# A change to a kernel

A Trainium2 kernel in raw Bass for eight cores. Each change is traced through the code before it is run; then its result is given, and at the end why.

## The inputs

From the reference program:

~~~python
kernel_name = 'mk_adaln_d1_jaxref_2048_7e5292'
~~~

The reference program's inputs, by name, type and shape, before any split over the cores:

~~~text
L0_attn_x: float32 [8, 2048, 2048]
L0_attn_Wq: float32 [2048, 2048]
L0_attn_Wk: float32 [2048, 512]
L0_attn_Wv: float32 [2048, 512]
L0_attn_Wo: float32 [2048, 2048]
L0_ffn_gate_w: float32 [2048, 6144]
L0_ffn_up_w: float32 [2048, 6144]
L0_ffn_down_w: float32 [6144, 2048]
L0_ffn_gate_scale: float32 [6144]
L0_ffn_up_scale: float32 [6144]
L0_ffn_down_scale: float32 [2048]
L0_c: float32 [8, 2048]
L0_wmod: float32 [2048, 12288]
~~~

## The kernel

This version passes the check below. Parts that the changes do not touch are left out, as marked.

~~~python
import math
from contextlib import ExitStack
import numpy as np
import concourse.bass as bass
import concourse.mybir as mybir
from concourse.bass_utils import run_bass_kernel_spmd
F32 = mybir.dt.float32
BF16 = mybir.dt.bfloat16
F8 = mybir.dt.float8e4
AF = mybir.ActivationFunctionType
ALU = mybir.AluOpType
AX = mybir.AxisListType
D = 2048
T = 2048
NK = 16
H, HK, HD = 16, 4, 128
I = 6144
NM = 48
EPS = 1e-5
QSCALE = 1.0 / math.sqrt(HD)
BIG = 1e30
SA, CA, GA_, SB, CB, GB_ = range(6)
_CACHE = {}
MODS = [(v, s) for s in range(4) for v in (SB, CB)]
MOD_STEP = [0, 1, 2, 3, 4, 5, 7, 8]
WB_SEQ = [["wv"] + [("m",) + MODS[i] for i in range(6)] + ["wq2"]
          + [("m", GA_, s) for s in range(4)],
          ["wk", "wq1"] + [("m",) + MODS[i] for i in (6, 7)] + ["wq3"]]
def attention_plan():
    plan = [[] for _ in range(262)]
    def put(tiles, first, slots):
        n = 16 * len(tiles)
        for i in range(n):
            sl = plan[first + i * slots // n]
            tile, kc = tiles[i // 16], i % 16
            if sl and sl[-1][0] == tile:
                sl[-1][2] = kc + 1
            else:
                sl.append([tile, kc, kc + 1])
    for j in range(15):
        tiles = [("q", j + 1, r) for r in range(4)]
        if j in MOD_STEP:
            tiles.append(("m",) + MODS[MOD_STEP.index(j)])
        if j == 12:
            tiles.insert(2, ("m", GA_, 0))
        if j == 13:
            tiles.insert(1, ("m", GA_, 1))
        if j == 14:
            tiles.insert(0, ("m", GA_, 2))
        put(tiles, 16 * j, 16)
    put([("m", GA_, 3)] + [("wo", t) for t in range(4)], 240, 20)
    return plan
PLAN = attention_plan()
HEAD = ([("k", tt, kh) for tt in range(2) for kh in range(4)]
        + [("v", tc) for tc in range(8, 16)]
        + [("k", tt, kh) for tt in range(2, 4) for kh in range(4)])
SA_BEHIND = {("k", 0, 3): 0, ("k", 1, 1): 1, ("k", 1, 3): 2, ("v", 9): 3,
             ("v", 11): 4, ("v", 14): 5, ("k", 2, 1): 6, ("k", 3, 1): 7}
def dense_order():
    order = [("m", CA, s) for s in range(4)]
    order += [("v", tc) for tc in range(8)]
    for tile in HEAD:
        order.append(tile)
        if tile in SA_BEHIND:
            order.append(("sa", SA_BEHIND[tile]))
    order += [("b", 0), ("b", 1)]
    order += [("q", 0, r) for r in range(4)]
    for sl in PLAN:
        order += [tile for tile, lo, hi in sl if hi == 16]
    order += [("wo", t) for t in range(4, 64)]
    return order
ORDER = dense_order()
IDX = {key: i for i, key in enumerate(ORDER)}
LN1 = [(b, dc) for b in range(4) for dc in range(16)]
LN2_WO = {w0 + i: (16 * b + 2 * i, 16 * b + 2 * i + 2)
          for b, w0 in enumerate((19, 35, 51)) for i in range(8)}
LN2_FF = {2 + i: (48 + 2 * i, 50 + 2 * i) for i in range(8)}
FF_MOD = {52: 0, 62: 1, 72: 2, 82: 3}
DN_LAG = [6 * tc // 8 for tc in range(8)]
NSL = 262
def pos(b):
    return (b + 2) % 4
def key_blocks(qc):
    return min(qc + 1, 5)
def build():
    nc = bass.Bass("TRN2", target_bir_lowering=False)
    stack = ExitStack()
    def dram(name, shape, dtype, kind):
        return nc.dram_tensor(name, shape, dtype, kind=kind).ap()
    xin = dram("x", [T, D], F32, "ExternalInput")
    wq = dram("wq", [D, H * HD], F32, "ExternalInput")
    wk = dram("wk", [D, HK * HD], F32, "ExternalInput")
    wv = dram("wv", [D, HK * HD], F32, "ExternalInput")
# ... lines 94 to 106 left out
    BASE, LIMIT = 16640, 229344
    def sb(name, shape, dtype, off):
        size = int(np.prod(shape[1:])) * mybir.dt.size(dtype)
        assert off % 32 == 0 and off + size <= LIMIT, (name, off, size)
        return nc.alloc_sbuf_tensor_at(name, shape, dtype, offset=off)
    O_S = BASE
    id_bf = sb("id_bf", [128, 128], BF16, O_S)
# ... lines 114 to 117 left out
    gsus = sb("gsus", [128, 96], F32, O_S + 1664)
    modc = sb("modc", [128, 4, 16], F32, O_S + 2048)
    bn = sb("bn", [128, 2, 24], F32, O_S + 2304)
    mv = sb("mv", [128, 32, 2], F32, O_S + 2496)
    vare = sb("vare", [128, 32], F32, O_S + 2752)
    sd = sb("sd", [128, 32], F32, O_S + 2880)
# ... lines 124 to 127 left out
    junk = sb("junk", [128, 2, 128], F32, O_S + 3232)
    bias = sb("bias", [128, 2, 4], F32, O_S + 4256)
    O_C = O_S + 4608
    csib = sb("csib", [128, 16, 128], BF16, O_C)
    wot = sb("wot", [128, 2, 512], F32, O_C)
    O_H = O_C + 4096
    h = sb("h", [128, 4, 16, 512], BF16, O_H)
    wos = sb("wos", [128, 4, 16, 512], BF16, O_H)
    fuse = sb("fuse", [128, NM, 1024], BF16, O_H)
    O_A = O_H + 65536
    at = sb("at", [128, 4, 16, 512], BF16, O_A)
    O_K = O_A + 65536
    k_fm = [sb("k_fm%d" % g, [128, T], BF16, off) for g, off in
            enumerate((O_A + 45056, O_A + 61440, O_K + 4096, O_K + 12288))]
    v_two = [sb("v_two0", [128, 2, 8192], BF16, O_A + 12288),
             sb("v_two1", [128, 2, 4096], BF16, O_K)]
    gu8 = sb("gu8", [128, 2, 2, 16, 512], F8, O_A + 32768)
    ga_b = sb("ga_b", [128, D], F32, O_K)
    gb_b = sb("gb_b", [128, D], F32, O_K)
    ds_b = sb("ds_b", [128, 4, 512], F32, O_K + 8192)
    yx = sb("yx", [128, 2, 512], F32, O_K + 8192)
    yt = sb("yt", [128, 2, 512], F32, O_K + 12288)
    O_B = O_K + 16384
    wb = sb("wb", [128, 2, 16, 512], BF16, O_B)
    x1c = [sb("x1c%d" % i, [128, D], F32, off) for i, off in
           enumerate((O_B + 16384, O_B + 24576, O_K + 8192))]
    ws = sb("ws", [128, 16, 512], BF16, O_B + 16384)
    O_Q = O_B + 32768
    q_fm = sb("q_fm", [128, 2, 4, 512], BF16, O_Q)
    s_p = sb("s_p", [128, 3, 640], BF16, O_Q + 8192)
    s_pt = sb("s_pt", [128, 2, 5, 4, 128], BF16, O_Q + 12032)
    h2st = sb("h2st", [128, 3, 512], BF16, O_Q + 16384)
    sy = sb("sy", [128, 2, 512], BF16, O_Q + 19456)
    h2b = [sb("h2b0", [128, 16, 512], BF16, O_B),
           sb("h2b1", [128, 16, 512], BF16, O_Q)]
    wa = [sb("wa%d" % i, [128, 16, 512], BF16, off) for i, off in
          enumerate((O_Q, O_H + 49152, O_H + 32768, O_K))]
    sah = sb("sah", [128, 2, 16, 256], BF16, O_Q)
    xs = [sb("xs%d" % i, [128, D], F32, O_A + 16384 * i + 4096) for i in range(2)]
    wq0 = [sb("wq0%d" % i, [128, 8, 512], BF16, O_A + 16384 * i + 4096)
           for i in range(2)]
    xh_at = [O_A + 16384 * (2 + i // 3) + 4096 * (i % 3) for i in range(6)]
    xh_at += [O_A, O_A + 16384]
    xh1 = [sb("xh1%d" % i, [128, D], BF16, xh_at[i]) for i in range(8)]
    sarep = sb("sarep", [128, 16, 128], BF16, O_A + 32768 + 4096)
    xh2 = [sb("xh2%d" % b, [128, 4, D], BF16, off) for b, off in
           enumerate((O_Q, O_A + 32768, O_A + 49152, O_A))]
    d8 = [sb("d8%d" % i, [128, 8, 512], F8, O_B + 16384 + 4096 * i)
          for i in range(4)]
    d8.append(sb("d84", [128, 8, 512], F8, O_C))
    d8 += [sb("d8%d" % i, [128, 8, 512], F8, O_A + 49152 + 4096 * (i - 5))
           for i in range(5, 8)]
    PSf = nc.alloc_psum_tensor("PSf", [128, 4096], F32)
    def bank(i, w=512):
        return PSf[:, 512 * i:512 * i + w]
    def sem(name):
        return stack.enter_context(nc.semaphore(name))
    d_c = sem("d_c")
    d_k = sem("d_k")
    d_m = sem("d_m")
    d_x = [sem("d_x%d" % i) for i in range(2)]
    d_wa = [sem("d_wa%d" % i) for i in range(4)]
    d_sah = [sem("d_sah%d" % i) for i in range(2)]
    d_wq0 = sem("d_wq0")
    d_wb = [sem("d_wb%d" % i) for i in range(2)]
    d_wo = [sem("d_wo%d" % i) for i in range(4)]
    d_ws = sem("d_ws")
    d_xr = [sem("d_xr%d" % i) for i in range(3)]
    d_x1 = [sem("d_x1%d" % i) for i in range(3)]
    d_gu = [sem("d_gu%d" % i) for i in range(2)]
    d_d8 = [sem("d_d8%d" % i) for i in range(8)]
    d_ds = sem("d_ds")
    d_hs = [sem("d_hs%d" % i) for i in range(3)]
    d_h2 = [sem("d_h2%d" % i) for i in range(2)]
    d_yx = [sem("d_yx%d" % i) for i in range(2)]
    d_y = [sem("d_y%d" % i) for i in range(2)]
# ... lines 204 to 208 left out
    ln_rs = sem("ln_rs")
    ln_xh = sem("ln_xh")
    ln_mm = sem("ln_mm")
    ln_ea = sem("ln_ea")
# ... lines 213 to 215 left out
    mod_c = sem("mod_c")
    sa_rep = sem("sa_rep")
    bias_c = sem("bias_c")
    hs_d = sem("hs_d")
    kb_d = sem("kb_d")
    kb_p = sem("kb_p")
    dt_mm = sem("dt_mm")
    dt_fr = [sem("dt_fr%d" % i) for i in range(2)]
    at_qk = sem("at_qk")
# ... lines 225 to 244 left out
    def slab(w, c0, n=512):
        return w[:, c0:c0 + n].rearrange("(c p) n -> p c n", p=128)
    def done(*tile):
        return IDX[tile] + 1
    def landed(*what):
        key = what[0] if len(what) == 1 else what
        for slot in range(2):
            if key in WB_SEQ[slot]:
                return slot, 16 * (WB_SEQ[slot].index(key) + 1)
    def x1_landed(e):
        e.wait_ge(d_x1[0], 96)
        e.wait_ge(d_x1[1], 80)
        e.wait_ge(d_x1[2], 80)
    def sync_program(e):
        e.dma_start(cvec[:, :], c_p).then_inc(d_c, 16)
        e.dma_start(gsus[:, :], gu_p).then_inc(d_c, 16)
        for n in range(16):
            if n >= 2:
                e.wait_ge(ln_xh, n - 1)
            e.dma_start(xs[n % 2][:, :],
                        xin[n * 128:(n + 1) * 128, :]).then_inc(d_x[n % 2], 16)
        def load_x(tc):
            e.dma_start(x1c[tc % 3][:, :], xin[tc * 128:(tc + 1) * 128, :]
                        ).then_inc(d_xr[tc % 3], 16)
        def store_h2(i):
            e.wait_ge(l2_ev, i + 1)
            i -= 32
            e.dma_start(h2s[:, i // 16, i % 16, :],
                        h2st[:, i % 3, :]).then_inc(d_hs[i % 3], 16)
        e.wait_ge(dt_mm, done("q", 15, 3))
        load_x(0)
        load_x(1)
        e.wait_ge(at_av, 64)
        load_x(2)
        for w in range(64):
            tc = w // 4
            if w % 4 == 3:
                e.wait_ge(wo_x1, w + 1)
                e.dma_start(x1s[tc * 128:(tc + 1) * 128, :],
                            x1c[tc % 3][:, :]).then_inc(d_x1[tc % 3], 16)
                if 1 <= tc and tc + 2 < 16:
                    e.wait_ge(d_x1[(tc - 1) % 3], 16 * ((tc - 1) // 3 + 1))
                    e.wait_ge(ln_xh, 16 + tc)
                    load_x(tc + 2)
            if w in LN2_WO:
# ... lines 290 to 294 left out
        x1_landed(e)
        e.wait_ge(ln_xh, 32)
        for s in range(4):
            e.dma_start(ds_b[:, s, :], ds_p[:, s * 512:(s + 1) * 512]
# ... lines 299 to 307 left out
            def load_yx(t):
                g = 32 * f + t
                s, tok = t // 8, f * 1024 + t % 8 * 128
                if g >= 2:
                    e.wait_ge(dn_y, g - 1)
                e.dma_start(yx[:, g % 2, :],
                            x1s[tok:tok + 128, s * 512:(s + 1) * 512]
                            ).then_inc(d_yx[g % 2], 16)
# ... lines 316 to 327 left out
    def gpsimd_program(e):
        e.dma_start(id_bf[:, :], ident).then_inc(d_k, 16)
        e.dma_start(s_mask[:, :, :], mask).then_inc(d_m, 16)
        def load_ca(s):
            e.dma_start(wa[s][:, :, :], slab(wmod, CA * D + s * 512)
                        ).then_inc(d_wa[s], 16)
        def load_sa(i):
            if i < 2:
                e.wait_ge(dt_mm, done("m", CA, 0))
            else:
                e.wait_ge(dt_mm, done("sa", i - 2))
            e.dma_start(sah[:, i % 2, :, :], slab(wmod, SA * D + i * 256, 256)
                        ).then_inc(d_sah[i % 2], 16)
        def load_wb(slot, w, c0):
            e.dma_start(wb[:, slot, :, :], slab(w, c0)).then_inc(d_wb[slot], 16)
        def load_mod(v, s):
            load_wb(landed("m", v, s)[0], wmod, v * D + s * 512)
        for s in range(4):
            load_ca(s)
        load_wb(0, wv, 0)
        load_wb(1, wk, 0)
        for i in range(5):
            load_sa(i)
        e.wait_ge(ln_xh, 16)
        for i in range(2):
            e.dma_start(wq0[i][:, :, :], wq[1024 * i:1024 * (i + 1), 0:512]
                        .rearrange("(c p) n -> p c n", p=128)).then_inc(d_wq0, 16)
        for i in range(5, 8):
            load_sa(i)
        e.wait_ge(bias_c, 2)
        load_mod(*MODS[0])
        load_wb(1, wq, 512)
        for g in range(1, 4):
            e.tensor_scalar(k_fm[g][:, :], k_fm[g][:, :], bias[:, 1, g:g + 1], None,
                            ALU.add).then_inc(kb_p, 1)
        for i in range(1, 3):
            e.wait_ge(dt_mm, done("m", *MODS[i - 1]))
            load_mod(*MODS[i])
        for i in range(3, 6):
            e.wait_ge(dt_mm, done("m", *MODS[i - 1]))
            load_mod(*MODS[i])
        e.wait_ge(dt_mm, done("m", *MODS[5]))
        load_wb(0, wq, 1024)
        e.wait_ge(dt_mm, done("q", 7, 3))
        load_mod(*MODS[6])
        e.wait_ge(dt_mm, done("m", *MODS[6]))
        load_mod(*MODS[7])
        e.wait_ge(dt_mm, done("m", *MODS[7]))
        load_wb(1, wq, 1536)
        for s in range(4):
            if s == 0:
                e.wait_ge(dt_mm, done("q", 11, 3))
            else:
                e.wait_ge(dt_mm, done("m", GA_, s - 1))
            load_mod(GA_, s)
            e.wait_ge(dt_mm, done("q", 12 + s, 3))
            e.dma_start(wos[:, s, :, :], slab(wo, s * 512)).then_inc(d_wo[s], 16)
        def load_gu(n):
            p = n % 12
            e.dma_start(gu8[:, n % 2, 0, :, :], slab(gw, p * 512)).then_inc(
                d_gu[n % 2], 16)
            e.dma_start(gu8[:, n % 2, 1, :, :], slab(uw, p * 512)).then_inc(
                d_gu[n % 2], 16)
        def load_d8(n):
            s, pc = n % 24 // 6, n % 6
            o = n - 8
            if o >= 0:
                if o % 6 == 5:
                    e.wait_ge(dn_mm, 8 * (o // 6 + 1))
                else:
                    e.wait_ge(dn_pc, 5 * (o // 6) + o % 6 + 1)
            e.dma_start(d8[n % 8][:, :, :],
                        dw[pc * 1024:(pc + 1) * 1024, s * 512:(s + 1) * 512]
                        .rearrange("(c p) n -> p c n", p=128)).then_inc(
                            d_d8[n % 8], 16)
        def load_gb(s):
            e.dma_start(ws[:, :, :], slab(wmod, GB_ * D + s * 512)).then_inc(d_ws, 16)
# ... lines 405 to 408 left out
        for p in range(2, 12):
            e.wait_ge(gu_mm, 8 * (p - 1))
            load_gu(p)
            if p == 6:
                x1_landed(e)
                e.wait_ge(ln_xh, 32)
                load_gb(0)
            if p in (8, 9, 10):
# ... lines 417 to 434 left out
    def tensor_program(e):
        def four(dst, chunks, dc):
            for c in range(4):
                mm = e.transpose(dst.bitcast(BF16)[:, c * 128:(c + 1) * 128],
                                 chunks[c][:, dc * 128:(dc + 1) * 128], id_bf[:, :])
            return mm
        def ln1_tile(L):
            b, dc = LN1[L]
            if dc == 0:
                e.wait_ge(ln_xh, 4 * (b + 1))
            if L >= 4:
                e.wait_ge(ln_ea if L % 2 == 0 else ln_ed, L // 2 - 1)
            k = b % 2 * 4
            four(bank(L % 4), xh1[k:k + 4], dc).then_inc(ln_mm, 1)
        def ln2_tile(i, base):
            b, dc = i // 16, i % 16
            if dc == 0:
                e.wait_ge(ln_xh, 20 + 4 * b)
            if i >= 4:
                e.wait_ge(l2_ev, i - 3)
            four(bank(base + i % 4), [xh2[b][:, c, :] for c in range(4)], dc
                 ).then_inc(l2_mm, 1)
        def dense(tile, lo=0, hi=16):
            t = IDX[tile]
            out = bank(6 + t % 2)
# ... lines 460 to 497 left out
            elif tile[0] == "k":
                tt, kh = tile[1:]
                if tile == ("k", 0, 0):
                    e.wait_ge(d_wb[1], 16)
                for kc in range(16):
                    mm = e.matmul(out, wb[:, 1, kc, kh * 128:(kh + 1) * 128],
                                  h[:, tt, kc, :],
                                  start=(kc == 0), stop=(kc == 15))
            elif tile[0] == "q":
                j, r = tile[1:]
                g, tt = j // 4, j % 4
                if lo == 0 and r == 0:
                    if j == 0:
                        e.wait_ge(d_wq0, 32)
                    if g == 0:
                        e.wait_ge(hs_d, 16 * (tt + 1))
                    elif tt == 0:
                        slot, count = landed("wq%d" % g)
                        e.wait_ge(d_wb[slot], count)
                for kc in range(lo, hi):
                    w = wq0[kc // 8][:, kc % 8, :] if g == 0 else wb[:, g % 2, kc, :]
                    mm = e.matmul(out, w[:, r * 128:(r + 1) * 128], h[:, tt, kc, :],
                                  start=(kc == 0), stop=(kc == 15))
            else:
                tc, s = tile[1] // 4, tile[1] % 4
                if lo == 0 and tc == 0:
                    e.wait_ge(d_wo[s], 16)
                if lo == 0 and s == 0:
                    e.wait_ge(at_ae, 49 + tc)
                for kc in range(lo, hi):
                    mm = e.matmul(out, at[:, pos(tc // 4), kc,
                                          tc % 4 * 128:(tc % 4 + 1) * 128],
                                  wos[:, s, kc, :],
                                  start=(kc == 0), stop=(kc == 15))
            if hi == 16:
                mm.then_inc(dt_mm, 1)
        e.wait_ge(d_k, 16)
        e.wait_ge(c_rep, 1)
        dense(("m", CA, 0))
        for s in range(1, 4):
            dense(("m", CA, s))
            for L in range(8 if s == 1 else 4):
                ln1_tile(L if s == 1 else 4 * s + L)
        for tc in range(8):
            dense(("v", tc))
            if tc < 4:
                for L in range(16 + 4 * tc, 20 + 4 * tc):
                    ln1_tile(L)
        for tile in HEAD:
            dense(tile)
            if tile in SA_BEHIND:
                dense(("sa", SA_BEHIND[tile]))
            if tile[:2] == ("k", 1):
                for L in range(32 + 4 * tile[2], 36 + 4 * tile[2]):
                    ln1_tile(L)
            if tile[0] == "v" and tile[1] < 12:
                for L in range(16 + 4 * tile[1], 20 + 4 * tile[1]):
                    ln1_tile(L)
        e.wait_ge(sa_rep, 1)
        for i in range(2):
            dense(("b", i))
        for r in range(4):
            dense(("q", 0, r))
        for m in range(NSL):
            todo = PLAN[m]
            if m < 256:
                j, r = m // 16, m % 4
                g, qc = j // 4, m // 4 % 16
                if m % 16 < 4:
                    q = IDX["q", j, r]
                    e.wait_ge(dt_fr[q % 2], q // 2 + 1)
                if m == 0:
                    e.wait_ge(kb_d, 1)
                    e.wait_ge(d_m, 16)
                    e.wait_ge(ln_ea, 32)
                    e.wait_ge(ln_ed, 32)
                elif m % 64 == 0:
                    e.wait_ge(kb_p, g)
# ... lines 576 to 582 left out
                e.matmul(PSf[:, o:o + 128 * n], ql,
                         k_fm[g][:, c0 * 128:(c0 + n) * 128],
                         start=True, stop=False, skip_group_check=True)
                if nb == 5:
                    e.matmul(PSf[:, o + 512:o + 640], ql,
                             k_fm[g][:, qc * 128:(qc + 1) * 128],
                             start=True, stop=False, skip_group_check=True)
                    e.matmul(PSf[:, o:o + 128], id_bf[:, :], s_mask[:, 0, :],
# ... lines 591 to 595 left out
            if todo:
                dense(*todo[0])
            if 2 <= m < 258:
                it = m - 2
# ... lines 600 to 608 left out
            for part in todo[1:]:
                dense(*part)
            if m >= 6 and (m - 6) % 4 == 0 and m - 6 < 256:
                k = (m - 6) // 4
                g, qc = k // 16, k % 16
# ... lines 614 to 630 left out
        for f in range(2):
# ... lines 632 to 673 left out
            for rnd in range(24 + DN_LAG[7]):
                for tc in range(8):
# ... lines 676 to 680 left out
                    if tc == 0:
                        e.wait_ge(d_d8[g % 8], 16 * (g // 8 + 1))
                    if tc == 0 and n == 0:
                        e.wait_ge(gu_fu, 96 * (f + 1))
                        e.wait_ge(gb_ok, 4)
                    q = 8 * (4 * f + s) + tc
                    if pc == 0 and q >= 8:
                        e.wait_ge(dn_ev, q - 7)
                    for mi in range(8):
# ... lines 690 to 698 left out
    def vector_program(e):
        own = [0]
        def mark(ins):
            own[0] += 1
            ins.then_inc(dv, 1)
        def settle():
            e.wait_ge(dv, own[0])
        def spread(n):
            settle()
            mark(e.bn_aggr(mv[:, n, :], bn[:, n % 2, :]))
            settle()
            e.tensor_scalar(vare[:, n:n + 1], mv[:, n, 1:2], EPS, None,
                            ALU.add).then_inc(ln_var, 1)
        def stats(n, tile):
            for i in range(4):
                mark(e.bn_stats(bn[:, n % 2, 6 * i:6 * i + 6],
                                tile[:, 512 * i:512 * (i + 1)]))
            spread(n)
        def inverse(n):
            e.wait_ge(ln_sd, n + 1)
            mark(e.reciprocal(rstd[:, n:n + 1], sd[:, n:n + 1]))
            settle()
        def ln1_chunk(n):
            if n < 16:
                e.wait_ge(d_x[n % 2], 16 * (n // 2 + 1))
                stats(n, xs[n % 2])
        def ln1_normal(n):
            inverse(n)
            if n in (8, 12):
                e.wait_ge(ln_mm, 16 if n == 8 else 32)
            e.tensor_scalar(xh1[n % 8][:, :], xs[n % 2][:, :], mv[:, n, 0:1],
                            rstd[:, n:n + 1], ALU.subtract,
                            ALU.mult).then_inc(ln_xh, 1)
        def ln1_evict(L):
            b, dc = LN1[L]
            e.wait_ge(ln_mm, L + 1)
            e.tensor_scalar(h[:, b, dc, :], bank(L % 4).bitcast(BF16)[:, 0:512],
                            modc[:, 1, dc:dc + 1], None, ALU.mult
                            ).then_inc(ln_ed, 1)
        def diagonals(t, dst, n):
            e.wait_ge(dt_mm, t + 1)
            eye = id_bf[:, :].unsqueeze(1).broadcast_to([128, 2, 128])
            for i in range(n // 2):
                settle()
                mark(e.tensor_tensor(
                    junk[:, :, :], bank(6 + t % 2)[:, i * 256:(i + 1) * 256]
                    .rearrange("p (a b) -> p a b", a=2), eye, ALU.mult))
                settle()
                ins = e.tensor_reduce(dst[:, 2 * i:2 * i + 2], junk[:, :, :], AX.X,
                                      ALU.add)
                if i < n // 2 - 1:
                    mark(ins)
            ins.then_inc(dt_fr[t % 2], 1)
            e.wait_ge(dt_fr[t % 2], t // 2 + 1)
        def mod_columns(t, v, s):
            row = {SA: 0, CA: 1, SB: 2, CB: 3}[v]
            dst = modc[:, row, 4 * s:4 * s + 4]
            diagonals(t, dst, 4)
            if v in (CA, CB):
                e.tensor_scalar(dst, dst, 1.0, None, ALU.add).then_inc(mod_c, 1)
        def replicate(dst, src, sig):
            for kc in range(16):
                ins = e.tensor_scalar(dst[:, kc, :], id_bf[:, :], 0.0,
                                      src[:, kc:kc + 1], ALU.mult, ALU.add)
            ins.then_inc(sig, 1)
        e.wait_ge(c_sil, 1)
        e.wait_ge(d_c, 32)
        e.wait_ge(d_k, 16)
        replicate(csib, csil, c_rep)
        ln1_chunk(0)
        for n in range(4):
            ln1_chunk(n + 1)
            ln1_normal(n)
        for s in range(2):
            mod_columns(IDX["m", CA, s], CA, s)
        e.wait_ge(mod_c, 2)
        for L in range(1, 8, 2):
            ln1_evict(L)
        for n in range(4, 8):
            ln1_chunk(n + 1)
            ln1_normal(n)
        for s in range(2, 4):
            mod_columns(IDX["m", CA, s], CA, s)
            e.wait_ge(mod_c, 1 + s)
            for L in range(4 * s + 1, 4 * s + 4, 2):
                ln1_evict(L)
        for L in range(17, 32, 2):
            ln1_evict(L)
        for n in range(8, 16):
            ln1_chunk(n + 1)
            ln1_normal(n)
        def sa_columns(i):
            diagonals(IDX["sa", i], modc[:, 0, 2 * i:2 * i + 2], 2)
        for tile in HEAD:
            if tile in SA_BEHIND:
                sa_columns(SA_BEHIND[tile])
            if tile[:2] == ("k", 1):
                for L in range(33 + 4 * tile[2], 36 + 4 * tile[2], 2):
                    ln1_evict(L)
            if tile[0] == "v" and tile[1] < 12:
                for L in range(17 + 4 * tile[1], 20 + 4 * tile[1], 2):
                    ln1_evict(L)
        replicate(sarep, modc[:, 0, :], sa_rep)
        def shift(b, dc):
            e.tensor_scalar(h[:, b, dc, :], h[:, b, dc, :], modc[:, 0, dc:dc + 1],
                            None, ALU.add).then_inc(hs_d, 1)
        for dc in range(16):
            shift(0, dc)
        for i in range(2):
            diagonals(IDX["b", i], bias[:, i, :], 4)
            e.sem_inc(bias_c, 1)
        e.tensor_scalar(k_fm[0][:, :], k_fm[0][:, :], bias[:, 1, 0:1], None,
                        ALU.add).then_inc(kb_d, 1)
        def q_evict(j, r):
            t = IDX["q", j, r]
            e.wait_ge(dt_mm, t + 1)
            e.tensor_scalar(q_fm[:, j % 2, r, :], bank(6 + t % 2), -QSCALE, None,
                            ALU.mult).then_inc(dt_fr[t % 2], 1)
        def gate_row(dst, src, sg):
            settle()
            mark(e.tensor_scalar(sg, src, 0.0, 2.0, ALU.is_ge, ALU.mult))
            settle()
            return e.scalar_tensor_tensor(dst, sg, 1.0, src, ALU.subtract, ALU.mult)
        def ga_evict(t, s):
            e.wait_ge(dt_mm, t + 1)
            dst = ga_b[:, s * 512:(s + 1) * 512]
            for half in range(2):
                part = dst[:, 256 * half:256 * (half + 1)]
# ... lines 827 to 832 left out
                else:
                    ins.then_inc(dt_fr[t % 2], 1)
                    e.wait_ge(dt_fr[t % 2], t // 2 + 1)
                mark(e.tensor_scalar(part, part, 0.25, None, ALU.max))
                settle()
                ins = e.scalar_tensor_tensor(part, sg, 1.0, part, ALU.subtract,
# ... lines 839 to 843 left out
        def wo_evict(w):
# ... lines 845 to 847 left out
            if w < 4:
                e.wait_ge(ga_ok, s + 1)
            e.wait_ge(dt_mm, t + 1)
            e.tensor_tensor(wot[:, w % 2, :], bank(6 + t % 2),
                            ga_b[:, s * 512:(s + 1) * 512],
                            ALU.mult).then_inc(dt_fr[t % 2], 1)
            e.wait_ge(dt_fr[t % 2], t // 2 + 1)
            if s == 0:
                e.wait_ge(d_xr[tc % 3], 16 * (tc // 3 + 1))
            e.tensor_tensor(x1, wot[:, w % 2, :], x1, ALU.add).then_inc(wo_x1, 1)
            e.wait_ge(wo_x1, w + 1)
            mark(e.bn_stats(bn[:, tc % 2, 6 * s:6 * s + 6], x1))
            if s == 3:
                spread(16 + tc)
        def ln2_scale(n):
            inverse(n)
            e.tensor_scalar(nmr[:, n:n + 1], mv[:, n, 0:1], rstd[:, n:n + 1], -1.0,
                            ALU.mult, ALU.mult).then_inc(ln_rs, 1)
        for r in range(4):
            for dc in range(4 * r, 4 * r + 4):
                shift(1, dc)
            q_evict(0, r)
        for m in range(NSL):
            if m < 32:
                shift(2 + m // 16, m % 16)
            if m < 256:
                w = 128 * key_blocks(m // 4 % 16)
                e.wait_ge(at_qk, m + 1)
                e.tensor_reduce(negmax[:, m % 2:m % 2 + 1],
                                PSf[:, m % 2 * 1024:m % 2 * 1024 + w], AX.X,
                                ALU.min).then_inc(at_mx, 1)
            if 1 <= m < 257:
                it = m - 1
                w = 128 * key_blocks(it // 4 % 16)
                e.wait_ge(at_ex, it + 1)
                mark(e.reciprocal(rsum[:, it % 2:it % 2 + 1],
                                  esum[:, it % 2:it % 2 + 1]))
                settle()
                e.tensor_scalar(s_p[:, it % 3, 0:w], s_p[:, it % 3, 0:w],
                                rsum[:, it % 2:it % 2 + 1], None,
                                ALU.mult).then_inc(at_nm, 1)
            if m >= 7 and (m - 7) % 4 == 0 and m - 7 < 256:
                k = (m - 7) // 4
                g, qc = k // 16, k % 16
                e.wait_ge(at_av, k + 1)
                e.tensor_scalar(
                    at[:, pos(qc // 4), 4 * g:4 * g + 4,
                       qc % 4 * 128:(qc % 4 + 1) * 128],
                    bank(5).rearrange("p (a b) -> p a b", a=4),
                    bias[:, 0, g:g + 1], None, ALU.add).then_inc(at_ae, 1)
            for tile, lo, hi in PLAN[m]:
                if hi < 16:
                    continue
                if tile[0] == "q":
                    q_evict(*tile[1:])
                elif tile[0] == "wo":
                    wo_evict(tile[1])
# ... lines 905 to 912 left out
        ln2_scale(31)
        replicate(csib, csil, c_rep2)
        for f in range(2):
            for u in range(96):
                g = 96 * f + u
                m, tt = u // 8 * 4 + u % 8 // 2, u % 2
                e.wait_ge(gu_si, g + 1)
                e.wait_ge(gu_mm, g + 1)
                e.scalar_tensor_tensor(
                    fuse[:, m, tt * 512:(tt + 1) * 512], bank(g % 2 * 2 + 1),
                    gsus[:, 48 + m:49 + m], sy[:, g % 2, :],
                    ALU.mult, ALU.mult).then_inc(gu_fu, 1)
                if f == 0 and u in FF_MOD:
                    s = FF_MOD[u]
                    dst = gb_b[:, s * 512:(s + 1) * 512]
# ... lines 928 to 937 left out
            for t in range(32):
# ... lines 939 to 948 left out
                e.tensor_tensor(yt[:, g % 2, :], yt[:, g % 2, :], yx[:, g % 2, :],
                                ALU.add).then_inc(dn_y, 1)
    def scalar_program(e):
        def root(n):
            e.wait_ge(ln_var, n + 1)
            e.sqrt(sd[:, n:n + 1], vare[:, n:n + 1]).then_inc(ln_sd, 1)
        def ln1_evict(L):
            b, dc = LN1[L]
            e.wait_ge(ln_mm, L + 1)
            e.activation(h[:, b, dc, :], bank(L % 4).bitcast(BF16)[:, 0:512],
                         AF.Identity, bias=0.0,
                         scale=modc[:, 1, dc:dc + 1]).then_inc(ln_ea, 1)
        def ln2_normal(n):
            e.wait_ge(ln_rs, n - 15)
            e.activation(xh2[n // 4 - 4][:, n % 4, :], x1c[(n - 16) % 3][:, :],
                         AF.Identity, bias=nmr[:, n:n + 1],
                         scale=rstd[:, n:n + 1]).then_inc(ln_xh, 1)
        def ln2_evict(i, base):
            b, dc = i // 16, i % 16
# ... lines 968 to 975 left out
            e.activation(dst, bank(base + i % 4).bitcast(BF16)[:, 0:512],
                         AF.Identity, bias=modc[:, 2, dc:dc + 1],
                         scale=modc[:, 3, dc:dc + 1]).then_inc(l2_ev, 1)
        def v_evict(tc):
            t = IDX["v", tc]
            e.wait_ge(dt_mm, t + 1)
            for i in range(2):
                ins = e.copy(v_two[i][:, :, tc * 128:(tc + 1) * 128],
                             bank(6 + t % 2)[:, i * 256:(i + 1) * 256]
                             .rearrange("p (a b) -> p a b", a=2))
            ins.then_inc(dt_fr[t % 2], 1)
        def k_evict(tt, kh):
            t = IDX["k", tt, kh]
            e.wait_ge(dt_mm, t + 1)
            e.copy(k_fm[kh][:, tt * 512:(tt + 1) * 512],
                   bank(6 + t % 2)).then_inc(dt_fr[t % 2], 1)
        e.wait_ge(d_c, 32)
        e.activation(csil[:, :], cvec[:, :], AF.Silu, bias=0.0,
                     scale=1.0).then_inc(c_sil, 1)
        for n in range(4):
            root(n)
        e.wait_ge(mod_c, 2)
        for L in range(0, 8, 2):
            ln1_evict(L)
        for n in range(4, 8):
            root(n)
        for s in range(2, 4):
            e.wait_ge(mod_c, 1 + s)
            for L in range(4 * s, 4 * s + 4, 2):
                ln1_evict(L)
        for tc in range(8):
            v_evict(tc)
            if tc < 4:
                ln1_evict(16 + 4 * tc)
                ln1_evict(18 + 4 * tc)
            if tc % 2 == 0:
                root(8 + tc // 2)
        for tile in HEAD:
            if tile[0] == "v":
                v_evict(tile[1])
                if tile[1] < 12:
                    ln1_evict(16 + 4 * tile[1])
                    ln1_evict(18 + 4 * tile[1])
                continue
            k_evict(*tile[1:])
            if tile[1] == 0:
                root(12 + tile[2])
            if tile[1] == 1:
                ln1_evict(32 + 4 * tile[2])
                ln1_evict(34 + 4 * tile[2])
        for m in range(258):
            if m >= 2:
                it = m - 2
                quad = it // 4
                nb = key_blocks(quad % 16)
                e.wait_ge(at_tr, it + 1)
                if it % 4 == 0 and quad >= 2:
                    e.wait_ge(at_av, quad - 1)
                e.copy(s_pt[:, quad % 2, 0:nb, it % 4, :],
                       bank(4).bitcast(BF16)[:, 0:128 * nb].rearrange(
                           "p (a b) -> p a b", a=nb)).then_inc(at_te, 1)
            if m < 256:
# ... lines 1038 to 1041 left out
                e.activation(s_p[:, m % 3, 0:w],
                             PSf[:, m % 2 * 1024:m % 2 * 1024 + w],
                             AF.Exp, bias=negmax[:, m % 2:m % 2 + 1],
                             scale=-1.0,
                             accum_out=esum[:, m % 2:m % 2 + 1]).then_inc(at_ex, 1)
        e.wait_ge(at_av, 64)
        for w in range(3, 64):
            if w % 4 == 3:
                root(16 + w // 4)
            if w % 4 == 1 and w >= 5:
                ln2_normal(15 + w // 4)
            if w in LN2_WO:
# ... lines 1054 to 1056 left out
        for f in range(2):
            for u in range(96):
# ... lines 1059 to 1061 left out
                if g >= 2:
                    e.wait_ge(gu_fu, g - 1)
                e.activation(sy[:, g % 2, :], bank(g % 2 * 2), AF.Silu, bias=0.0,
                             scale=gsus[:, m:m + 1]).then_inc(gu_si, 1)
                if f == 0 and u in LN2_FF:
                    for i in range(*LN2_FF[u]):
                        ln2_evict(i, 4)
# ... lines 1069 to 1076 left out
def _host_consts():
    i = np.arange(128)[:, None]
    j = np.arange(128)[None, :]
    mask = np.zeros((128, 2, 128), np.float32)
    mask[:, 0, :] = np.where(j > i, 0.0, BIG)
    mask[:, 1, :] = np.where(j <= i, 0.0, BIG)
    return mask, np.eye(128, dtype=np.float32)
# ... lines 1084 to 1116 left out
~~~

## The check

Each version is built for the chip and then run in the instruction-level simulator with its race detector on. The run must end, and the outputs must be finite and agree with the reference within bounds. A version can fail by a data race, a semaphore race, a deadlock, NaN or inf, wrong values, a read of memory that it has not written, or a refusal by the build. The simulator fills memory that was never written with NaN and refuses most reads of bytes that still belong to an earlier tile. The race detector takes semaphore waits and drains, with what follows from them, as order. Queue order serves between TensorE's matmuls and transposes, except in the row-tile case below; on another engine it does not order a compute instruction's write after an earlier compute instruction's read, whatever the distance. It also counts as data races, when nothing orders them, two engines on one PSUM bank and 32-partition quadrant, reads included; two matmuls from different row tiles of one tiling mode into one bank and quadrant; and two Pool instructions in which different Q7 cores both read or both write the same 16 partitions, the cores being counted from each operand's start partition. A wait on an engine's compute instruction covers its earlier compute instructions. Most reads of SBUF or PSUM bytes last written under another tensor's name are refused, padding included.

## Change 1, to the kernel above

~~~diff
--- before.py
+++ after.py
@@ -51,20 +51,19 @@
     put([("m", GA_, 3)] + [("wo", t) for t in range(4)], 240, 20)
     return plan
 PLAN = attention_plan()
-HEAD = ([("k", tt, kh) for tt in range(2) for kh in range(4)]
+HEAD = ([("v", tc) for tc in range(8)]
+        + [("k", tt, kh) for tt in range(2) for kh in range(4)]
         + [("v", tc) for tc in range(8, 16)]
         + [("k", tt, kh) for tt in range(2, 4) for kh in range(4)])
-SA_BEHIND = {("k", 0, 3): 0, ("k", 1, 1): 1, ("k", 1, 3): 2, ("v", 9): 3,
-             ("v", 11): 4, ("v", 14): 5, ("k", 2, 1): 6, ("k", 3, 1): 7}
+SA_BEHIND = {("v", 7): 0, ("k", 0, 3): 1, ("k", 1, 3): 2, ("v", 10): 3,
+             ("v", 13): 4, ("k", 2, 0): 5, ("k", 2, 3): 6, ("k", 3, 1): 7}
 def dense_order():
     order = [("m", CA, s) for s in range(4)]
-    order += [("v", tc) for tc in range(8)]
     for tile in HEAD:
         order.append(tile)
         if tile in SA_BEHIND:
             order.append(("sa", SA_BEHIND[tile]))
-    order += [("b", 0), ("b", 1)]
-    order += [("q", 0, r) for r in range(4)]
+    order += [("q", 0, 0), ("q", 0, 1), ("b", 1), ("q", 0, 2), ("b", 0), ("q", 0, 3)]
     for sl in PLAN:
         order += [tile for tile, lo, hi in sl if hi == 16]
     order += [("wo", t) for t in range(4, 64)]
@@ -161,9 +160,10 @@
     h2b = [sb("h2b0", [128, 16, 512], BF16, O_B),
            sb("h2b1", [128, 16, 512], BF16, O_Q)]
     wa = [sb("wa%d" % i, [128, 16, 512], BF16, off) for i, off in
-          enumerate((O_Q, O_H + 49152, O_H + 32768, O_K))]
+          enumerate((O_Q, O_H + 16384, O_H + 32768, O_K))]
     sah = sb("sah", [128, 2, 16, 256], BF16, O_Q)
-    xs = [sb("xs%d" % i, [128, D], F32, O_A + 16384 * i + 4096) for i in range(2)]
+    xs = [sb("xs%d" % i, [128, D], F32, off) for i, off in
+          enumerate((O_A + 4096, O_A + 20480, O_H + 49152, O_H + 57344))]
     wq0 = [sb("wq0%d" % i, [128, 8, 512], BF16, O_A + 16384 * i + 4096)
            for i in range(2)]
     xh_at = [O_A + 16384 * (2 + i // 3) + 4096 * (i % 3) for i in range(6)]
@@ -185,7 +185,7 @@
     d_c = sem("d_c")
     d_k = sem("d_k")
     d_m = sem("d_m")
-    d_x = [sem("d_x%d" % i) for i in range(2)]
+    d_x = [sem("d_x%d" % i) for i in range(4)]
     d_wa = [sem("d_wa%d" % i) for i in range(4)]
     d_sah = [sem("d_sah%d" % i) for i in range(2)]
     d_wq0 = sem("d_wq0")
@@ -259,10 +259,10 @@
         e.dma_start(cvec[:, :], c_p).then_inc(d_c, 16)
         e.dma_start(gsus[:, :], gu_p).then_inc(d_c, 16)
         for n in range(16):
-            if n >= 2:
-                e.wait_ge(ln_xh, n - 1)
-            e.dma_start(xs[n % 2][:, :],
-                        xin[n * 128:(n + 1) * 128, :]).then_inc(d_x[n % 2], 16)
+            if n >= 4:
+                e.wait_ge(ln_xh, n - 3)
+            e.dma_start(xs[n % 4][:, :],
+                        xin[n * 128:(n + 1) * 128, :]).then_inc(d_x[n % 4], 16)
         def load_x(tc):
             e.dma_start(x1c[tc % 3][:, :], xin[tc * 128:(tc + 1) * 128, :]
                         ).then_inc(d_xr[tc % 3], 16)
@@ -345,6 +345,7 @@
         for s in range(4):
             load_ca(s)
         load_wb(0, wv, 0)
+        e.wait_ge(d_x[3], 32)
         load_wb(1, wk, 0)
         for i in range(5):
             load_sa(i)
@@ -354,9 +355,11 @@
                         .rearrange("(c p) n -> p c n", p=128)).then_inc(d_wq0, 16)
         for i in range(5, 8):
             load_sa(i)
+        e.wait_ge(dt_mm, done("b", 1))
+        load_wb(1, wq, 512)
+        e.wait_ge(dt_mm, done("b", 0))
+        load_mod(*MODS[0])
         e.wait_ge(bias_c, 2)
-        load_mod(*MODS[0])
-        load_wb(1, wq, 512)
         for g in range(1, 4):
             e.tensor_scalar(k_fm[g][:, :], k_fm[g][:, :], bias[:, 1, g:g + 1], None,
                             ALU.add).then_inc(kb_p, 1)
@@ -538,11 +541,6 @@
             dense(("m", CA, s))
             for L in range(8 if s == 1 else 4):
                 ln1_tile(L if s == 1 else 4 * s + L)
-        for tc in range(8):
-            dense(("v", tc))
-            if tc < 4:
-                for L in range(16 + 4 * tc, 20 + 4 * tc):
-                    ln1_tile(L)
         for tile in HEAD:
             dense(tile)
             if tile in SA_BEHIND:
@@ -550,14 +548,19 @@
             if tile[:2] == ("k", 1):
                 for L in range(32 + 4 * tile[2], 36 + 4 * tile[2]):
                     ln1_tile(L)
-            if tile[0] == "v" and tile[1] < 12:
+            if tile[0] == "v" and tile[1] < 4:
                 for L in range(16 + 4 * tile[1], 20 + 4 * tile[1]):
                     ln1_tile(L)
+            if tile[0] == "v" and 8 <= tile[1] < 12:
+                for L in range(16 + 4 * tile[1], 20 + 4 * tile[1]):
+                    ln1_tile(L)
+        dense(("q", 0, 0))
+        dense(("q", 0, 1))
         e.wait_ge(sa_rep, 1)
-        for i in range(2):
-            dense(("b", i))
-        for r in range(4):
-            dense(("q", 0, r))
+        dense(("b", 1))
+        dense(("q", 0, 2))
+        dense(("b", 0))
+        dense(("q", 0, 3))
         for m in range(NSL):
             todo = PLAN[m]
             if m < 256:
@@ -719,14 +722,13 @@
             mark(e.reciprocal(rstd[:, n:n + 1], sd[:, n:n + 1]))
             settle()
         def ln1_chunk(n):
-            if n < 16:
-                e.wait_ge(d_x[n % 2], 16 * (n // 2 + 1))
-                stats(n, xs[n % 2])
+            e.wait_ge(d_x[n % 4], 16 * (n // 4 + 1))
+            stats(n, xs[n % 4])
         def ln1_normal(n):
             inverse(n)
             if n in (8, 12):
                 e.wait_ge(ln_mm, 16 if n == 8 else 32)
-            e.tensor_scalar(xh1[n % 8][:, :], xs[n % 2][:, :], mv[:, n, 0:1],
+            e.tensor_scalar(xh1[n % 8][:, :], xs[n % 4][:, :], mv[:, n, 0:1],
                             rstd[:, n:n + 1], ALU.subtract,
                             ALU.mult).then_inc(ln_xh, 1)
         def ln1_evict(L):
@@ -765,18 +767,19 @@
         e.wait_ge(d_c, 32)
         e.wait_ge(d_k, 16)
         replicate(csib, csil, c_rep)
-        ln1_chunk(0)
-        for n in range(4):
-            ln1_chunk(n + 1)
-            ln1_normal(n)
+        def ln1_block(b):
+            ln1_chunk(4 * b)
+            for n in range(4 * b, 4 * b + 4):
+                if n % 4 < 3:
+                    ln1_chunk(n + 1)
+                ln1_normal(n)
+        ln1_block(0)
         for s in range(2):
             mod_columns(IDX["m", CA, s], CA, s)
         e.wait_ge(mod_c, 2)
         for L in range(1, 8, 2):
             ln1_evict(L)
-        for n in range(4, 8):
-            ln1_chunk(n + 1)
-            ln1_normal(n)
+        ln1_block(1)
         for s in range(2, 4):
             mod_columns(IDX["m", CA, s], CA, s)
             e.wait_ge(mod_c, 1 + s)
@@ -784,31 +787,29 @@
                 ln1_evict(L)
         for L in range(17, 32, 2):
             ln1_evict(L)
-        for n in range(8, 16):
-            ln1_chunk(n + 1)
-            ln1_normal(n)
+        ln1_block(2)
         def sa_columns(i):
             diagonals(IDX["sa", i], modc[:, 0, 2 * i:2 * i + 2], 2)
         for tile in HEAD:
             if tile in SA_BEHIND:
                 sa_columns(SA_BEHIND[tile])
+            if tile == ("v", 7):
+                ln1_block(3)
             if tile[:2] == ("k", 1):
                 for L in range(33 + 4 * tile[2], 36 + 4 * tile[2], 2):
                     ln1_evict(L)
-            if tile[0] == "v" and tile[1] < 12:
+            if tile[0] == "v" and 8 <= tile[1] < 12:
                 for L in range(17 + 4 * tile[1], 20 + 4 * tile[1], 2):
                     ln1_evict(L)
-        replicate(sarep, modc[:, 0, :], sa_rep)
         def shift(b, dc):
             e.tensor_scalar(h[:, b, dc, :], h[:, b, dc, :], modc[:, 0, dc:dc + 1],
                             None, ALU.add).then_inc(hs_d, 1)
         for dc in range(16):
             shift(0, dc)
-        for i in range(2):
+        replicate(sarep, modc[:, 0, :], sa_rep)
+        def bias_columns(i):
             diagonals(IDX["b", i], bias[:, i, :], 4)
             e.sem_inc(bias_c, 1)
-        e.tensor_scalar(k_fm[0][:, :], k_fm[0][:, :], bias[:, 1, 0:1], None,
-                        ALU.add).then_inc(kb_d, 1)
         def q_evict(j, r):
             t = IDX["q", j, r]
             e.wait_ge(dt_mm, t + 1)
@@ -864,9 +865,15 @@
             e.tensor_scalar(nmr[:, n:n + 1], mv[:, n, 0:1], rstd[:, n:n + 1], -1.0,
                             ALU.mult, ALU.mult).then_inc(ln_rs, 1)
         for r in range(4):
+            q_evict(0, r)
             for dc in range(4 * r, 4 * r + 4):
                 shift(1, dc)
-            q_evict(0, r)
+            if r == 1:
+                bias_columns(1)
+                e.tensor_scalar(k_fm[0][:, :], k_fm[0][:, :], bias[:, 1, 0:1], None,
+                                ALU.add).then_inc(kb_d, 1)
+            if r == 2:
+                bias_columns(0)
         for m in range(NSL):
             if m < 32:
                 shift(2 + m // 16, m % 16)
@@ -1003,23 +1010,21 @@
             e.wait_ge(mod_c, 1 + s)
             for L in range(4 * s, 4 * s + 4, 2):
                 ln1_evict(L)
-        for tc in range(8):
-            v_evict(tc)
-            if tc < 4:
-                ln1_evict(16 + 4 * tc)
-                ln1_evict(18 + 4 * tc)
-            if tc % 2 == 0:
-                root(8 + tc // 2)
         for tile in HEAD:
             if tile[0] == "v":
-                v_evict(tile[1])
-                if tile[1] < 12:
-                    ln1_evict(16 + 4 * tile[1])
-                    ln1_evict(18 + 4 * tile[1])
+                tc = tile[1]
+                v_evict(tc)
+                if tc < 4 or 8 <= tc < 12:
+                    ln1_evict(16 + 4 * tc)
+                    ln1_evict(18 + 4 * tc)
+                if tc < 4:
+                    root(8 + tc)
+                if tc == 6:
+                    root(12)
                 continue
             k_evict(*tile[1:])
-            if tile[1] == 0:
-                root(12 + tile[2])
+            if tile[1] == 0 and tile[2] < 3:
+                root(13 + tile[2])
             if tile[1] == 1:
                 ln1_evict(32 + 4 * tile[2])
                 ln1_evict(34 + 4 * tile[2])
~~~

### Trace

1. The hunks, in diff order.
 - `HEAD` now begins with v0..v7; `SA_BEHIND` is rekeyed; the order around q(0,r) and b interleaves to q0, q1, b1, q2, b0, q3.
 - `wa[1]` moves to O_H+16384; `xs` grows to four slots, two of them at O_H+49152 and O_H+57344.
 - `d_x` grows to four semaphores; the sync loop loads `xs[n % 4]` and waits `ln_xh >= n - 3`.
 - Pool adds `e.wait_ge(d_x[3], 32)` and splits the reload of `wb` behind b1 and b0.
 - TensorE drops the separate v loop, folds it into HEAD, and interleaves q and b.
 - VectorE: `ln1_chunk` loses its bound, `ln1_block` replaces the look-ahead loops, `ln1_block(3)` sits at ("v", 7), `replicate(sarep)` follows the shifts, and bias and `k_fm[0]` move among the q evictions.
 - ScalarE: one HEAD loop with `root(8 + tc)` for tc<4, `root(12)` at v6, `root(13..15)` behind k(0,0..2).

2. Space and overlays. `h` has four blocks of 16 * 512 * 2 = 16384 bytes. `wa[1]` covers h block 1, `wa[2]` block 2, and `xs[2]`, `xs[3]` (8192 bytes each) block 3. Are h writes able to hit live bytes? Block 1 is written by evictions from L=16, whose transposes follow ("m", CA, 3) on TensorE, so `ln_mm` covers the reads of `wa[1]`. Block 3 starts at L=48, where `ln1_tile` waits `ln_xh >= 16`, after `ln1_normal(15)` read `xs[3]`. Both overlays are closed.

3. The x ring. n=4 waits `ln_xh >= 1` and goes into `xs[0]`, which `ln1_normal(0)` has read. n=7 waits 4; n=15 waits 12 and refills `xs[3]`, last read by `ln1_normal(11)`. VectorE waits `16 * (n // 4 + 1)`: n=3 wants 16, n=7 32, n=15 64. These counts agree. The Pool wait for `d_x[3] >= 32` is met by n=3 and n=7; n=11 is issued only after `ln_xh >= 8`, which needs n=7 landed, so the level has one meaning.

4. The look-ahead. The old VectorE loop for n=4..7 called `ln1_chunk(n + 1)`, so chunk 8, and with it `ln_var` 9, came before ("m", CA, 2..3) and before any odd eviction from L=17 on. The new `ln1_block(1)` runs `if n % 4 < 3: ln1_chunk(n + 1)`: its chunks are 4, 5, 6, 7. `ln_var` stands at 8 after it. Chunk 8 is the first call in `ln1_block(2)`, which stands behind the kept lines `for L in range(17, 32, 2): ln1_evict(L)`.

5. Who needs `ln_var` 9? ScalarE's `root(8)` does `e.wait_ge(ln_var, n + 1)`, i.e. 9. In the new HEAD loop, tc=0 gives `v_evict(0)`, `ln1_evict(16)`, `ln1_evict(18)`, `root(8)`. Can VectorE reach chunk 8 while ScalarE sits there? It must first do `ln1_evict(31)`, which waits `ln_mm >= 32`, so TensorE must issue all tiles through L=31.

6. TensorE with ScalarE held at `root(8)`. ScalarE has evicted L = 0, 2, 4, 6 (four), then 8, 10 and 12, 14 (four), then 16 and 18: `ln_ea` = 10. The waits of `ln1_tile` are `ln_ea if L % 2 == 0 else ln_ed, L // 2 - 1`.
 - L=20 wants `ln_ea >= 9`: met. L=21 wants `ln_ed >= 9`, odd evictions through 17: met by VectorE.
 - L=22 wants 10: met. L=23 wants `ln_ed >= 10`, through L=19: met.
 - L=24, behind v2, wants `ln_ea >= 11`, which includes the eviction of L=20.

 The eviction of L=20 is ScalarE's work at tc=1, after `root(8)` in its program. TensorE therefore stops at L=24 at the latest, with `ln_mm` at 24.

7. Closing the ring. VectorE evicts 17, 19, 21, 23, and then `ln1_evict(25)` waits `ln_mm >= 26`, which stays at 24. VectorE never reaches `ln1_chunk(8)`; `ln_var` stays 8; `root(8)` never passes; `ln1_evict(20)` never runs; L=24 never issues. `ln_var` is incremented in `spread` alone among the printed lines, and the LN2 callers of `spread` come much later on the same VectorE program. The lines left out of `dense` can only add waits ahead of L=24; they cannot raise `ln_ea`. An engine's program does not pass its own blocked wait, so no schedule escapes.

8. Was this ring absent before? Formerly `root(8)` was met by the early chunk 8. The next one, `root(9)`, stood at tc=2 after evictions 24 and 26, giving `ln_ea` = 14, just what L=30 wants. VectorE then got through L=31 to chunk 9. The difference is exactly the lost look-ahead combined with `root(8)` staying at tc=0.

9. Remaining places, briefly.
 - `xh1` reuse at n=8 and 12 keeps its `ln_mm` waits of 16 and 32; block 3 at v7 comes after L=31 in TensorE order.
 - `sa_columns(0)` at ("v", 7) matches sa 0 after v7 in `dense_order`.
 - Roots 12..15 would have their chunks in block 3 at v7. `root(12)` at v6 would hold ScalarE until `ln1_block(3)`, which follows sa 0. v7 and sa 0 use alternate banks, and sa 0's bank needs only v6, already evicted, so this one would pass.
 - `k_fm[0]` gets its bias after b1 and before the `kb_d` wait at m=0.
 - The Pool reload of `wb` slot 1 waits for b1, slot 0 for b0. Some of the waits inside `dense` for sa and b are left out and are not judged.

10. Weighing. The loads, overlays and new slots before the stop are ordered by `ln_xh`, `d_x` and `ln_mm`, so no race is seen to come earlier, and no operand gives the build a cause to refuse. The three-engine ring ScalarE `root(8)`, TensorE L=24, VectorE `ln1_evict(25)` is certain on every schedule. The forecast is a hang during the first v tiles.

Verdict before the run: it deadlocks (chance of passing: 3 in 100).

### Result

The version deadlocked.

~~~text
DeadlockException: Deadlock detected!
simulate(): machine quiescent with 5 timeline(s) still parked — deadlock:
  Core 0: PE waits for ACT, ACT waits for DVE, DVE waits for PE.
  Core 0: PE is stuck at I-1057 (EventSemaphore, just before kernel.py:441): ln_ea (Sem155) is 10 and must be >= 11. ACT I-21789 (Activation, kernel.py:965) would add 1, but comes 6 instructions after I-21783, where ACT is stuck; 21 more instructions would add to it.
  Core 0: ACT is stuck at I-21783 (EventSemaphore, just before kernel.py:961): ln_var (Sem150) is 8 and must be >= 9. DVE I-17966 (TensorScalarPtr, kernel.py:713) would add 1, but comes 16 instructions after I-17950, where DVE is stuck; 23 more instructions would add to it.
  Core 0: DVE is stuck at I-17950 (EventSemaphore, just before kernel.py:737): ln_mm (Sem154) is 24 and must be >= 26. PE I-1061 (Matmult, kernel.py:441) would add 1, but comes 4 instructions after I-1057, where PE is stuck; 39 more instructions would add to it.
  Core 0: PL is stuck at I-581 (EventSemaphore, just before kernel.py:339): dt_mm (Sem165) is 7 and must be >= 13. PE I-1093 (Matmult, kernel.py:497) would add 1, but comes 36 instructions after I-1057, where PE is stuck; 178 more instructions would add to it.
  Core 0: SP is stuck at I-147 (EventSemaphore, just before kernel.py:264): ln_xh (Sem153) is 8 and must be >= 9. ACT I-23263 (Activation, kernel.py:970) would add 1, but comes 1480 instructions after I-21783, where ACT is stuck; 23 more instructions would add to it.
~~~

## Why change 1 failed

Another version passed the same check. Against the failing version:

~~~diff
--- before.py
+++ after.py
@@ -1017,14 +1017,12 @@
                 if tc < 4 or 8 <= tc < 12:
                     ln1_evict(16 + 4 * tc)
                     ln1_evict(18 + 4 * tc)
-                if tc < 4:
-                    root(8 + tc)
-                if tc == 6:
-                    root(12)
+                if 4 <= tc < 8:
+                    root(4 + tc)
                 continue
             k_evict(*tile[1:])
-            if tile[1] == 0 and tile[2] < 3:
-                root(13 + tile[2])
+            if tile[1] == 0:
+                root(12 + tile[2])
             if tile[1] == 1:
                 ln1_evict(32 + 4 * tile[2])
                 ln1_evict(34 + 4 * tile[2])
~~~

The message shows a cycle of three engines. `ln1_block(1)` computes chunks 4 to 7 only, because of `if n % 4 < 3: ln1_chunk(n + 1)`, so `ln_var` stays at 8. Chunk 8 now comes after `for L in range(17, 32, 2): ln1_evict(L)`.

ScalarE, after `v_evict(0)` and evictions 16 and 18, meets `root(8 + tc)`, which waits for `ln_var >= 9`. `ln_ea` is then 8 + 2 = 10. The matrix engine's L=24 needs 24 // 2 - 1 = 11, so `ln_mm` stops at 24. VectorE's `ln1_evict(25)` needs 26, and chunk 8 lies behind it. The Pool and SP waits, `dt_mm >= 13` and `ln_xh >= 9`, only follow from this.

The first kernel had the same root at tc=0, `root(8 + tc // 2)`. There the old look-ahead had already run chunk 8.

In the repair, `if 4 <= tc < 8:` with `root(4 + tc)` puts root(8) behind evictions 16 to 30. Tiles through L=31 can then issue and VectorE reaches chunk 8, so the cycle is cured. `root(12 + tile[2])` places the rest to match.

The message shows the rule: an engine stays at its unmet wait, and its later instructions do not run. A chip would hang too, since the Trainium skill's page on debugging hangs names an unsatisfiable set of semaphore waits as a cause.

The trace in hindsight. The forecast was right. Steps 4 to 7 decided it, and the result confirms their figures: `ln_var` 8 against 9, `ln_ea` 10 against 11, `ln_mm` 24 against 26. Step 8's account of the earlier kernel recounts correctly: eight evictions plus six give 14, which L=30 wants. It is right about this ring but leaves out a second one: `root(8 + tc)` also moved root(9) from tc=2 to tc=1, where `ln_ea` would be 12 while L=28 needs 13, and chunk 9 lies behind `ln1_evict(29)`. Restoring the look-ahead alone would therefore have left a hang, while the repair moves root(9) behind eviction 30 as well.

Step 7 partly rested on left-out lines of `dense`; the message shows the matrix engine parked at the `ln_ea` wait, which settles that. Step 9's view that `root(12)` at v6 would pass is not run, since the repair moves it to k(0,0). The doubts about overlays, `d_x[3]` and the `wb` reloads are settled for the simulator by the passing version, which keeps those lines.

To carry over. When a look-ahead is removed from one engine's loop, find each wait on another engine that the early item used to meet, and check whether the late item now stands behind work that needs that waiting engine to go on.
